# A change to a kernel

A Trainium2 kernel in raw Bass. Each change is traced through the code before it is run; then its result is given, and at the end why.

## The inputs

From the reference program:

~~~python
kernel_name = 'mk_recurrent_d1_jaxref_r8_0e30f8'
~~~

The reference program's inputs, by name, type and shape:

~~~text
L0_attn_x: float32 [4, 512, 256]
L0_attn_Wq: float32 [256, 128]
L0_attn_Wk: float32 [256, 128]
L0_attn_Wkg1: float32 [256, 16]
L0_attn_Wkg2: float32 [16, 128]
L0_attn_bkg2: float32 [128]
L0_attn_Wv: float32 [256, 256]
L0_attn_Wg: float32 [256, 256]
L0_attn_bg: float32 [256]
L0_attn_Wo: float32 [256, 256]
L0_attn_ln1_w: float32 [256]
L0_attn_ln2_w: float32 [256]
L0_attn_W1: float32 [256, 704]
L0_attn_W3: float32 [256, 704]
L0_attn_W2: float32 [704, 256]
L0_ffn_router_w: float32 [16, 256]
L0_ffn_expert_bias: float32 [16]
L0_ffn_gate_proj: float32 [16, 256, 224]
L0_ffn_up_proj: float32 [16, 256, 224]
L0_ffn_down_proj: float32 [16, 224, 256]
~~~

## The kernel

This version passes the check below. Parts that the changes do not touch are left out, as marked.

~~~python
from contextlib import ExitStack
import concourse.bass as bass
from concourse import mybir
F32 = mybir.dt.float32
F32R = mybir.dt.float32r
F16 = mybir.dt.float16
I32 = mybir.dt.int32
U32 = mybir.dt.uint32
ALU = mybir.AluOpType
ACT = mybir.ActivationFunctionType
AX = mybir.AxisListType
P = 128
# ... lines 13 to 15 left out
NEWTON = 3
def sem_chain(eng, sem, base, per=0, it=0, between=None):
    count = [base]
    def step(ins):
        if ins is None:
            return count[0]
        count[0] += 1
        ins.then_inc(sem, 1)
        if between:
            between()
        eng.wait_ge(sem, it * per + count[0])
        return count[0]
    return step
def build_block(nc, x, Wq, Wk, Wkg1, Wkg2, bkg2, Wv, Wg, bg, Wo, ln1_w, ln2_w, W1, W3, W2,
                router_w, expert_bias, gate_proj, up_proj, down_proj, out):
    B, L, D = x.shape
    T = B * L
    NT = T // P
    TPB = L // P
    KC = D // P
    E, _, I = gate_proj.shape
    F = W1.shape[1]
    QK = Wq.shape[1]
    R = Wkg1.shape[1]
    H = 16
    KD = QK // H
    HD = D // H
    DH = HD // KC
# ... lines 44 to 48 left out
    ROW = D + 2 + E
    SCALE_C, TOKEN_C, WEIGHT_C = D, D + 1, D + 2
    HK = I // 2
    IC = 2
    assert QK == P and D == 2 * P and B * H * KD * HD == 4 * P * HD and L == 512
    QC, KCOL, ZC, VC, GC = 0, QK, 2 * QK, 3 * QK, 3 * QK + D
    WA = 3 * QK + 2 * D
    FT = [(c * P, min(P, F - c * P)) for c in range((F + P - 1) // P)]
    NF = len(FT)
    FULL = F // P * P
    REST = F - FULL
    assert 2 * REST == P
    HP = [slice(0, P)] * (NF - 1) + [slice(REST, P)]
    xr = x.rearrange("b l d -> (b l) d").rearrange("(t p) d -> p t d", p=P)
    outr = out.rearrange("b l d -> (b l) d").rearrange("(t p) d -> p t d", p=P)
    v_dram = nc.dram_tensor("v_scratch", (B, HD, H, L), F32, kind="Internal").ap()
    rows_dram = nc.dram_tensor("rows_scratch", (SLOTS, ROW), F32, kind="Internal").ap()
    y_dram = [nc.dram_tensor(f"y_scratch{i}", (T + P, D), F32, kind="Internal").ap() for i in range(2)]
    with ExitStack() as ctx:
        def sem(name):
            return ctx.enter_context(nc.semaphore(name))
        def sb(name, shape, dt, scope=ctx):
            return scope.enter_context(nc.sbuf_tensor(name, shape, dt))
        xn = sb("xn", [P, NT, D], F32)
        ident = sb("ident", [P, P], F32)
        ident16 = sb("ident16", [P, P], F16)
# ... lines 75 to 78 left out
        sumk = sb("sumk", [P, 2 * P - H], F32)
# ... lines 80 to 97 left out
        att = ExitStack()
        q_sb = sb("q_sb", [P, T], F32, att)
        k_sb = sb("k_sb", [P, T], F32, att)
# ... lines 101 to 108 stand in the diff
        zexp = sb("zexp", [P, L], F32, pre1)
        zln = sb("zln", [P, L], F32, pre1)
        pre1.close()
        vrep = sb("vrep", [P, 2, 2, L], F32, att)
        kv = sb("kv", [P, 2, 2, L], F32, att)
        st = sb("st", [P, 2, 2, L], F32, att)
        qs = sb("qs", [P, 2, 2, L], F32, att)
        zrow_f = sb("zrow", [P, 2 * P + 32], F32, att)
# ... lines 117 to 150 stand in the diff
        lg = rsb("lg")
        mx = rsb("mx", (P, NT))
# ... lines 153 to 171 left out
        prod = rsb("prod")
        slot_f = rsb("slot_f", (P, TOP, NT))
# ... lines 174 to 183 stand in the diff
        w_gu = w_gu_f[:, :, :].bitcast(F16).rearrange("p e (a c n) -> p e a c n", a=2, c=KC)
# ... lines 185 to 198 stand in the diff
        mm_ps = ctx.enter_context(nc.psum_tensor("mm_ps", [P, 4, 512], F32))
        sum_ps = ctx.enter_context(nc.psum_tensor("sum_ps", [P, 2, 512], F32))
# ... lines 201 to 216 stand in the diff
        x_in = [sem(f"row_in{i}") for i in range(UN)]
        raw_in = [sem(f"raw_in{i}") for i in range(E // 2)]
        vr_in = [s["vr_in0"], s["vr_in1"]]
        vt_out = [s["vt_out0"], s["vt_out1"]]
        def rsqrt_seed(step, r, v, magic=RSQRT_MAGIC):
# ... lines 222 to 256 left out
        def triple(pe, out_ap, pairs):
            for n, (lhsT, rhs) in enumerate(pairs):
                last = nc.tensor.matmul(out_ap, lhsT, rhs, start=(n == 0), stop=(n == len(pairs) - 1))
            return last
        U = HD // 2
        TOK = lambda b: bass.ds(b * L, L)
        TILES = lambda b, i=0, n=TPB: bass.ds(b * TPB + i, n)
        pair_bc = lambda ap: ap.rearrange("p (a l) -> p a l", a=1).to_broadcast((P, 2, L))
        def wait(eng, sem_, value):
            if not isinstance(value, int) or value > 0:
                eng.wait_ge(sem_, value)
# ... lines 268 to 290 left out
        def _(sp):
            for c in range(B):
                sp.dma_start(xn[:, c * TPB:(c + 1) * TPB, :], xr[:, c * TPB:(c + 1) * TPB, :]).then_inc(xq[c], 16)
            for w, col in ((Wq, QC), (Wk, KCOL)):
                sp.dma_start(wa_raw[:, :, col:col + QK], w.rearrange("(c p) n -> p c n", p=P)).then_inc(s["wa_in"], 16)
            for w, col in ((Wv, VC), (Wg, GC)):
                sp.dma_start(wa_raw[:, :, col:col + D], w.rearrange("(c p) n -> p c n", p=P)).then_inc(s["wa_in"], 16)
            for i, w in enumerate((W1, W3)):
                w_rows = w.rearrange("(c p) n -> p c n", p=P)
                sp.dma_start(w13_raw[:, :, i * FULL:(i + 1) * FULL], w_rows[:, :, 0:FULL]).then_inc(s["w13_in"], 16)
# ... lines 301 to 311 stand in the diff
                for c in range(2):
                    sp.wait_ge(s["vt_ready"], b * 2 + (c + 1))
                    sp.dma_start(v_dram[bass.ds(b, 1), c * DH:(c + 1) * DH].rearrange("b d h l -> (b d h) l"),
                                 vt[:, c, :]).then_inc(vt_out[c], 16)
            def load_values(b, u):
                for j in range(2):
                    src = v_dram[bass.ds(b, 1), 2 * u + j].rearrange("b h l -> (b h) l")
# ... lines 319 to 329 left out
            for u in range(2, U):
                sp.wait_ge(s["kv_ready"], u + 1)
                load_values(0, u)
            with sp.Fori(1, B) as b:
                for u in range(U):
                    sp.wait_ge(s["kv_ready"], b * U + (u + 1))
                    load_values(b, u)
# ... lines 337 to 357 stand in the diff
            sp.dma_start(xback_f[:, :, :], xr).then_inc(s["xr_in"], 16)
            with sp.Fori(1, GROUPS) as g:
# ... lines 360 to 376 left out
        def _(pool):
# ... lines 378 to 410 left out
            for c in range(KC):
                raw = w13_raw[:, c, :]
# ... lines 413 to 427 stand in the diff
                for _, (t, j) in zip(range(n), scatters):
                    nc.gpsimd.indirect_dma_start(
                        rows_dram, bass.IndirectOffsetOnAxis(ap=slot_u[:, j, t:t + 1], axis=0),
                        rows[:, t, :], None).then_inc(s["scatter"], 16)
            pool.sem_inc(s["qs_ready"], 2)
            def step_fn(a, b, c, u):
                if a is not None:
                    pool.wait_ge(s["st_ready"], a * 2 * U + (2 * u + 6))
                    pool.wait_ge(s["gla_used"], a * U + (u + 1))
# ... lines 437 to 448 stand in the diff
            pool.sem_inc(s["y_slots"], UN)
            pool.wait_ge(s["y_zero"], 16 * U)
            def add_out(g, u):
                pool.wait_ge(s["ye_ready"], g * UN + (u + 3))
                wait(pool, y_out[u % 2], g * (16 * UN // 2) + 16 * (u // 2))
# ... lines 454 to 467 left out
        def _(act):
            chain = sem_chain(act, s["act_chain"], 0)
# ... lines 470 to 472 left out
            with nc.allow_non_contiguous_dma(reason="a few hundred numbers"):
# ... lines 474 to 477 left out
                act.dma_start(bz[:, :], strided(bkg2, 0, [[1, KD], [KD, H], [1, 1]])).then_inc(s["small_in"], 16)
                for c in range(KC):
                    act.dma_start(bgT[:, c:c + 1], strided(bg, c * DH, [[1, DH], [HD, H], [1, 1]])).then_inc(s["small_in"], 16)
                act.dma_start(eb[:, :], expert_bias.rearrange("(a e) -> a e", a=1).to_broadcast((P, E))).then_inc(s["small_in"], 16)
            nc.scalar.preload_act_table_set("natural_log_exp_and_others")
# ... lines 483 to 488 stand in the diff
            act.wait_ge(s["wz_ready"], 1)
            for c in range(KC):
                nc.scalar.activation(hk_view(w_a[:, 0, c, ZC:ZC + QK], False), hk_view(Zp[:, c, :], True), ACT.Copy,
                                     scale=ln1[:, c:c + 1]).then_inc(s["wprep_act"], 1)
# ... lines 493 to 495 left out
            act.sem_inc(s["evac_act"], 2)
# ... lines 497 to 505 left out
            def turn(b, more):
# ... lines 507 to 529 left out
                nc.scalar.activation(a_sb[:, bass.ds(b * L, L)], zls[:, :], ACT.Exp, scale=1.0 / NORMALIZER)\
                    .then_inc(s["a_ready"], 1)
            act.wait_ge(s["zero_row"], 1)
            for j in range(TPB):
                evac_rows(j, j)
# ... lines 535 to 540 stand in the diff
            nc.scalar.preload_act_table(ACT.Silu)
            act.sem_inc(s["oT_evac"], 2)
            act.wait_ge(s["lg_ready"], 1)
# ... lines 544 to 613 stand in the diff
            act.sem_inc(s["he_ready"], 2)
            act.sem_inc(s["ye_ready"], 2)
            def tile_silu(g, u):
                t = g * UN
                act.wait_ge(s["eg_ready"], t + (u + 3))
# ... lines 619 to 657 left out
        def _(dve):
# ... lines 659 to 662 left out
            dve.sem_inc(s["evac_dve"], 2)
            for c in range(B):
                dve.wait_ge(xq[c], 16)
                for t in range(c * TPB, (c + 1) * TPB):
                    nc.vector.bn_stats(bst[:, t, :], xn[:, t, :]).then_inc(s["stats"], 1)
# ... lines 668 to 670 left out
            dve.wait_ge(s["stats"], 2 * NT)
# ... lines 672 to 677 stand in the diff
            nc.vector.tensor_copy(wk1T[:, :, :], WK1p).then_inc(s["wk1_copied"], 1)
            dve.wait_ge(s["ln1k_ready"], 1)
            n = 0
            for c in range(KC):
                for (lo_ap, in_ap, scale), (hi_ap, _, _) in zip(wparts(c, 1), wparts(c, 0)):
# ... lines 683 to 714 left out
            with dve.Fori(0, B) as b:
                dve.wait_ge(s["zls_ready"], b + 1)
                dve.wait_ge(s["proj_ready"], b * 7 + 2)
                nc.vector.tensor_scalar(zb[:, :], M[1], bz[:, 0:1], None, ALU.add).then_inc(s["evac_dve"], 1)
# ... lines 719 to 723 left out
                    nc.vector.tensor_copy(vt[:, c, :], M[(3 + c) % 4]).then_inc(s["evac_dve"], 1)
                    dve.wait_ge(s["evac_dve"], b * 3 + (4 + c))
                    dve.sem_inc(s["vt_ready"], 1)
                dve.wait_ge(s["zln_ready"], b + 1)
                nc.vector.scalar_tensor_tensor(out=zls[:, :], in0=zb[:, :], scalar=0.0, in1=zln[:, :],
                                               op0=ALU.min, op1=ALU.subtract).then_inc(s["zls_ready"], 1)
            dve.sem_inc(s["kv_ready"], 2)
            dve.sem_inc(s["st_ready"], 4)
            def recurrence(a, u):
# ... lines 733 to 739 stand in the diff
                if isinstance(a, int) and a == 0 and u == 0:
# ... lines 741 to 748 stand in the diff
            dve.wait_ge(s["a_ready"], B)
            dve.wait_ge(s["prep_done"], 1)
            def first_recurrence():
                for u in range(U):
# ... lines 753 to 768 left out
            nc.vector.tensor_tensor(lg[:, :, :], LG, cb, ALU.mult).then_inc(s["lg_ready"], 1)
# ... lines 770 to 772 left out
            nc.vector.tensor_reduce(mx[:, :], lg[:, :, :], AX.X, ALU.max).then_inc(s["dve_max"], 1)
# ... lines 774 to 820 left out
            def name_tiles():
# ... lines 822 to 826 left out
                step(nc.vector.tensor_reduce(own1[:, :], owner[:, :, :], AX.X, ALU.add))
                nc.vector.tensor_scalar(tile_expert[:, 0:SLOT_TILES], own1[:, :], float(E - 1), None, ALU.min)\
                    .then_inc(s["tiles_named"], 1)
            for _ in first:
# ... lines 831 to 837 stand in the diff
                    dve.wait_ge(s["ewh_ready"], e + 1)
                    nc.vector.tensor_tensor(w_gu[:, e, 1, :, :], gu_raw[:, e + 1, :, :], w_gu[:, e, 0, :, :],
                                            ALU.subtract).then_inc(s["ew_ready"], 1)
            dve.sem_inc(s["xe_ready"], 2)
            def rows_out(g, u):
# ... lines 843 to 860 stand in the diff
                if a is not None and not (isinstance(a, int) and a == 0):
# ... lines 862 to 901 stand in the diff
                            xt = xn[:, TILES(b, 2 * i, 2), :].rearrange("p t d -> p (t d)")
                            nc.vector.tensor_tensor(xt, PS[i], xt, ALU.add).then_inc(s["xb_ready"], 1)
                    if u == 6:
                        chain = sem_chain(dve, s["row_dve"], 0, 2 + 3 * NEWTON, b)
                        dve.wait_ge(s["ms_ready"], b * 4 + 4)
                        chain(nc.vector.tensor_scalar(grow[0][:, :], grow[3][:, :], -0.5 / D, -0.5 * EPS, ALU.mult, ALU.add))
                        chain(rsqrt_seed(chain, grow[1][:, :], grow[0][:, :], NEG_HALF_MAGIC))
# ... lines 909 to 919 stand in the diff
                        gated(c, u)
                if b is not None and u == 4:
                    dve.wait_ge(s["gs_ready"], b + 1)
                    for i in range(2):
                        dve.wait_ge(s["tpb_ready"], b * 2 + (i + 1))
                        nc.vector.tensor_tensor(gs[:, i, :], PS[i], gs[:, i, :], ALU.mult).then_inc(s["og_ready"], 1)
                if c is not None:
                    if u == 7 and isinstance(c, int) and c == B - 1:
# ... lines 928 to 930 left out
                    if u == 7:
# ... lines 932 to 938 stand in the diff
            def hidden(g, u):
                dve.wait_ge(s["sl_ready"], g * UN + (u + 1))
                dve.wait_ge(s["ht_ready"], g * UN + (u + 1))
                nc.vector.scalar_tensor_tensor(out=h[:, u % 2, :], in0=M[u % 2][:, I:2 * I], scalar=X[:, u, SCALE_C:SCALE_C + 1],
# ... lines 943 to 964 left out
        def _(pe):
# ... lines 966 to 1014 left out
            pe.wait_ge(s["lg_ready"], 1)
            pe.wait_ge(s["evac_dve"], 3 * B + 2)
            pe.wait_ge(s["evac_act"], 4 * B + 2)
            pe.sem_inc(s["gla_used"], 2)
            pe.sem_inc(s["w2_ready"], 2)
# ... lines 1020 to 1030 stand in the diff
                pe.wait_ge(x_in[u], 16 * (g + 1))
                pe.wait_ge(s["xe_ready"], g * UN + (u + 1))
                for n in range(2 * KC):
                    last = nc.tensor.matmul(PS[u % 2][:, n * P:(n + 1) * P], X16[:, u, n * P:(n + 1) * P], ident16[:, :],
                                            start=True, stop=True)
# ... lines 1036 to 1060 stand in the diff
            def step_fn(a, b, c, u):
                if c is not None and u < NF:
                    gate_up_mlp(c, u)
                if a is not None and u > 0:
# ... lines 1065 to 1072 stand in the diff
                                t, kc = 2 * i + n // 2, n % 2
                                pe.wait_ge(s["oT_evac"], b * 2 + (kc + 3))
# ... lines 1075 to 1105 stand in the diff
                    read_out(a, u)
            turns(pe, step_fn)
# ... lines 1108 to 1110 left out
            pe.sem_inc(s["eg_ready"], 2)
# ... lines 1112 to 1176 left out
~~~

## The check

Each version is built for the chip and then run in the instruction-level simulator with its race detector on. The run must end, and the outputs must be finite and agree with the reference within bounds. A version can fail by a data race, a semaphore race, a deadlock, NaN or inf, wrong values, a read of memory that it has not written, or a refusal by the build. The simulator fills memory that was never written with NaN and refuses most reads of bytes that still belong to an earlier tile.

## Change 1, to the kernel above

~~~diff
--- before.py
+++ after.py
@@ -101,8 +101,6 @@
         a_sb = sb("a_sb", [P, T], F32, att)
         pre1 = ExitStack()
         w13_raw = sb("w13_raw", [P, KC, 2 * F], F32, pre1)
-        wo_raw = sb("wo_raw", [P, KC, D], F32, pre1)
-        w2_raw = sb("w2_raw", [P, NF, D], F32, pre1)
         vt = sb("vt", [P, 2, L], F32, pre1)
         zb = sb("zb", [P, L], F32, pre1)
         zabs = sb("zabs", [P, L], F32, pre1)
@@ -117,34 +115,20 @@
         zrow = zrow_f[:, 0:ROW]
         sb("fill1", [P, KC * 2 * I - 2 * P - 32], F32, att)
         g_sb = sb("g_sb", [P, KC, T], F32, att)
-        wo_h = sb("wo_h", [P, KC, D], F32R, att)
-        wo_l = sb("wo_l", [P, KC, D], F32R, att)
+        wo = sb("wo", [P, KC, D], F32, att)
         w13 = sb("w13", [P, 2, KC, 2 * F], F16, att)
-        w2_h = sb("w2_h", [P, NF, D], F32R, att)
-        w2_l = sb("w2_l", [P, NF, D], F32R, att)
-        rows = sb("rows", [P, NT, ROW], F32, att)
-        rows16 = rows[:, :, :].bitcast(F16)
+        w2 = sb("w2", [P, NF, D], F32, att)
         pre = ExitStack()
         w_a = sb("w_a", [P, 2, KC, WA], F16, pre)
-        anT = sb("anT", [P, 2, KC, T], F16, pre)
         wa_raw = sb("wa_raw", [P, KC, WA], F32, pre)
         wk2 = sb("wk2", [R, QK], F32, pre)
         wk1 = sb("wk1", [P, KC, R], F32, pre)
         wk1T = sb("wk1T", [R, KC, P], F32, pre)
         rw_raw = sb("rw_raw", [E, D], F32, pre)
         rw = sb("rw", [P, 2, KC, E], F16, pre)
+        wv_mean = sb("wv_mean", [P, KC, H], F32, pre)
         zls = sb("zls", [P, L], F32, pre)
         pre.close()
-        oT = sb("oT", [P, KC, L], F32, att)
-        ot = sb("ot", [P, TPB, D], F32, att)
-        on = sb("on", [P, TPB, D], F32, att)
-        gs = sb("gs", [P, KC, L], F32, att)
-        og_h = sb("og_h", [P, KC, L], F32R, att)
-        og_l = sb("og_l", [P, KC, L], F32R, att)
-        an2 = sb("an2", [P, TPB, 2, D], F16, att)
-        an2T = sb("an2T", [P, 2, KC, L], F16, att)
-        ghead = [sb(f"ghead{i}", [P, TPB * H], F32, att) for i in range(4)]
-        grow = [sb(f"grow{i}", [P, TPB], F32, att) for i in range(4)]
         rt = ExitStack()
         def rsb(name, shape=(P, NT, E), dt=F32):
             return sb(name, list(shape), dt, rt)
@@ -174,10 +158,22 @@
         owner = rsb("owner", (1, SLOT_TILES, E))
         own1 = rsb("own1", (1, SLOT_TILES))
         rt.close()
+        an2T = sb("an2T", [P, 2, KC, L], F16, att)
         sg = sb("sg", [P, 2, L], F32, att)
-        hf = sb("hf", [P, 2, L], F32, att)
-        h_h = sb("h_h", [P, NF, L], F32R, att)
-        h_l = sb("h_l", [P, NF, L], F32R, att)
+        h_mlp = sb("h_mlp", [P, NF, L], F32, att)
+        sb("fill_rt", [P, 640], F32, att)
+        rows = sb("rows", [P, NT, ROW], F32, att)
+        rows16 = rows[:, :, :].bitcast(F16)
+        pre2 = ExitStack()
+        anT = sb("anT", [P, 2, KC, T], F16, pre2)
+        pre2.close()
+        oT = sb("oT", [P, KC, L], F32, att)
+        on = sb("on", [P, TPB, D], F32, att)
+        sq = sb("sq", [P, TPB, D], F32, att)
+        gs = sb("gs", [P, KC, L], F32, att)
+        an2 = sb("an2", [P, TPB, D], F32, att)
+        ghead = [sb(f"ghead{i}", [P, TPB * H], F32, att) for i in range(3)]
+        grow = [sb(f"grow{i}", [P, TPB], F32, att) for i in range(4)]
         att.close()
         UN = 16
         w_gu_f = sb("w_gu", [P, E + 1, KC * 2 * I], F32)
@@ -185,14 +181,13 @@
         gu_raw = w_gu_f[:, :, :].rearrange("p e (c n) -> p e c n", c=KC)
         X = sb("X", [P, UN, ROW], F32)
         X16 = X[:, :, :].bitcast(F16)
-        sb("fill2", [P, KC * T + 2 * KC * D - UN * ROW], F32)
+        sb("fill2", [P, KC * T + KC * D - UN * ROW], F32)
         xT = sb("xT", [P, 2, 2, KC, P], F16)
         y = sb("y", [P, UN, D], F32)
         sl = sb("sl", [P, 2, I], F32)
         h = sb("h", [P, 2, I], F32)
         hT = sb("hT", [HK, 2, IC, P], F32)
         xback_f = sb("xback", [P, NT, D], F32)
-        sb("fill3", [P, 2 * KC * F + 2 * NF * D + NT * ROW - UN * D - 2 * KC * P - 4 * I - 2 * IC * P - NT * D], F32)
         wd = sb("wd", [HK, E, IC, D], F32)
         sum_f = w_gu_f[:, :, :].rearrange("p e n -> p (e n)")
         turn_ps = ctx.enter_context(nc.psum_tensor("turn_ps", [P, 2, 512], F32))
@@ -201,16 +196,17 @@
         PS = T0, T1 = [turn_ps[:, i, :] for i in range(2)]
         M = [mm_ps[:, i, :] for i in range(4)]
         O0, O1 = [sum_ps[:, i, :] for i in range(2)]
+        K_BANK, A_BANK = M[3], O1
+        NBANK = 3
         s = {n: sem(n) for n in """
             const_pool const_dve x_in0 x_in1 x_in2 x_in3 wa_in wz_in small_in stats rsq_seed rsq_done1 rsq_seed2
             rsq_done2 xn_ready anh_ready anl_ready wk1_t wk1_copied wz_ready rw_t wprep_act wprep_dve w13_in
             wo_in w2_in zero_fill tp_ready tp_evac proj_ready evac_act evac_dve zb_ready zln_ready zls_ready
             a_ready logits_ready dve_chain pool_chain act_chain exp_ready m16_ready cum_ready route_ready ex_in
-            scatter zero_row ln1k_ready cscale dve_max vt_ready vt_out0 vt_out1 prep_done lg_ready vr_in0 vr_in1
-            kv_ready st_ready qs_ready gla_used oT_evac pool_turn act_turn tpo_ready ot_ready oc_ready sq_ready
-            head_dve on_ready on_part tpb_ready gs_ready og_ready ogh_ready ogl_ready wo_ready xb_ready ms_ready
-            row_dve row_rstd an2h_ready an2l_ready tpn_ready an2T_evac gu_ready sg_ready hf_ready hh_ready
-            hl_ready w2_ready xc_ready y_zero ew_ready ewh_ready wd_in xt_ready xe_ready eg_ready sl_ready
+            scatter zero_row ln1k_ready cscale wv_mean wv_ready dve_max vt_ready vt_out0 vt_out1 prep_done lg_ready vr_in0 vr_in1
+            k_bank a_bank kv_ready st_ready qs_ready gla_used oT_evac pool_turn act_turn tpo_ready sq_ready
+            head_dve on_ready tpb_ready gs_ready og_ready wo_ready xb_ready ms_ready
+            row_dve row_rstd an2_ready tpn_ready an2hi_ready an2lo_ready gu_ready sg_ready hf_ready w2_ready xc_ready y_zero ew_ready ewh_ready wd_in xt_ready xe_ready eg_ready sl_ready
             hm_ready ht_ready he_ready dn_ready ye_ready y_out0 y_out1 y_slots act_turn3 xr_in ysum_ready
             silu_ready tile_chain tiles_named fin_mul out_ready out_done""".split()}
         y_out = [s["y_out0"], s["y_out1"]]
@@ -301,11 +297,11 @@
                 sp.dma_start(w13_raw[:, :, 2 * FULL + i * REST:2 * FULL + (i + 1) * REST],
                              w_rows[:, :, FULL:F]).then_inc(s["w13_in"], 16)
             for c in range(KC):
-                sp.dma_start(wo_raw[:, c, :], bass.AP(tensor=Wo.tensor, offset=Wo.offset + c * DH * D,
+                sp.dma_start(wo[:, c, :], bass.AP(tensor=Wo.tensor, offset=Wo.offset + c * DH * D,
                                                       ap=[[D, DH], [HD * D, H], [1, D]])).then_inc(s["wo_in"], 16)
             nfull = F // P
-            sp.dma_start(w2_raw[:, 0:nfull, :], W2[0:nfull * P].rearrange("(c p) n -> p c n", p=P)).then_inc(s["w2_in"], 16)
-            sp.dma_start(w2_raw[HP[-1], nfull, :], W2[nfull * P:F]).then_inc(s["w2_in"], 16)
+            sp.dma_start(w2[:, 0:nfull, :], W2[0:nfull * P].rearrange("(c p) n -> p c n", p=P)).then_inc(s["w2_in"], 16)
+            sp.dma_start(w2[HP[-1], nfull, :], W2[nfull * P:F]).then_inc(s["w2_in"], 16)
             sp.sem_inc(vt_out[0], 16)
             sp.sem_inc(vt_out[1], 16)
             def store_values(b):
@@ -337,21 +333,22 @@
             sp.wait_ge(s["gla_used"], U * B + 2)
             sp.wait_ge(s["zero_fill"], 16 * NT)
             sp.wait_ge(s["y_zero"], 16 * U)
-            for e in range(E):
-                wait(sp, s["ew_ready"], e - 3)
+            def load_gate_up(e):
                 for i, w in enumerate((gate_proj, up_proj)):
                     sp.dma_start(gu_raw[:, e + 1, :, i * I:(i + 1) * I],
                                  w[e].rearrange("(c p) n -> p c n", p=P)).then_inc(raw_in[e // 2], 16)
+            for e in range(E):
+                load_gate_up(e)
             def load_down(e0, e1):
                 sp.dma_start(wd[:, e0:e1, :, :].rearrange("p e i d -> p (e i) d"),
                              down_proj[e0:e1].rearrange("e (i p) d -> p (e i) d", p=HK)).then_inc(s["wd_in"], 16)
             def load_rows(g, u):
                 sp.dma_start(X[:, u, :], rows_dram[bass.ds((g * UN + u) * P, P), :]).then_inc(x_in[u], 16)
-            sp.wait_ge(s["tpn_ready"], 4 * B)
-            load_down(0, E - 2)
+            sp.wait_ge(s["tpn_ready"], KC * B)
             sp.wait_ge(s["scatter"], 16 * NT * TOP)
             for u in range(UN):
                 load_rows(0, u)
+            load_down(0, E - 2)
             sp.wait_ge(s["gu_ready"], 2 * NF * B)
             load_down(E - 2, E)
             attention_over(sp)
@@ -413,15 +410,6 @@
                 step(nc.gpsimd.tensor_scalar(raw, raw, ln2[:, c:c + 1], 1.0, ALU.mult, ALU.mult))
                 step(nc.gpsimd.tensor_scalar(w13[:, 0, c, :], raw, 1.0, 1.0, ALU.mult, ALU.mult))
                 step(nc.gpsimd.tensor_tensor(w13[:, 1, c, :], raw, w13[:, 0, c, :], ALU.subtract))
-            pool.wait_ge(s["wo_in"], 16 * KC)
-            pool.wait_ge(s["w2_in"], 32)
-            nf = F // P
-            parts = [(wo_raw[:, :, :], wo_h[:, :, :], wo_l[:, :, :]),
-                     (w2_raw[:, 0:nf, :], w2_h[:, 0:nf, :], w2_l[:, 0:nf, :]),
-                     (w2_raw[HP[-1], nf, :], w2_h[HP[-1], nf, :], w2_l[HP[-1], nf, :])]
-            for raw, hi, lo in parts:
-                step(nc.gpsimd.tensor_scalar(hi, raw, 1.0, 1.0, ALU.mult, ALU.mult))
-                step(nc.gpsimd.tensor_tensor(lo, raw, hi.bitcast(F32), ALU.subtract))
             pool.sem_inc(s["prep_done"], 1)
             scatters = iter([(t, j) for t in range(NT) for j in range(TOP)])
             def scatter(n):
@@ -437,12 +425,12 @@
                     pool.sem_inc(s["pool_turn"], 1)
                     nc.gpsimd.tensor_tensor(qs[:, u % 2, :, :], st[:, u % 2, :, :], pair_bc(q_sb[:, TOK(a)]),
                                             ALU.mult).then_inc(s["qs_ready"], 1)
-                if isinstance(b, int) and b == 0 and u == 0:
+                if b == 0 and u == 0:
                     pool.wait_ge(s["route_ready"], 1)
                     pool.wait_ge(s["zero_fill"], 16 * NT)
                     pool.wait_ge(s["anl_ready"], NT)
                 if b is not None:
-                    scatter(3)
+                    scatter(2)
             turns(pool, step_fn)
             pool.wait_ge(s["pool_turn"], U * B)
             pool.wait_ge(s["scatter"], 16 * NT * TOP)
@@ -483,6 +471,7 @@
             act.wait_ge(s["wa_in"], 64)
             act.wait_ge(s["small_in"], 16 * NSMALL)
             act.wait_ge(s["ln1k_ready"], 1)
+            act.wait_ge(s["wv_ready"], 1)
             for c in range(KC):
                 for out_ap, in_ap, scale in wparts(c, 0):
                     nc.scalar.activation(out_ap, in_ap, ACT.Copy, scale=scale).then_inc(s["wprep_act"], 1)
@@ -535,6 +524,14 @@
             with act.Fori(0, B - 1) as b:
                 turn(b, True)
             turn(B - 1, False)
+            def fill_bank(bank, src, a, ready):
+                nc.scalar.activation(bank, src[:, TOK(a)], ACT.Copy).then_inc(s[ready], 1)
+            act.wait_ge(s["evac_act"], 4 * B + 2)
+            act.wait_ge(s["evac_dve"], 3 * B + 2)
+            fill_bank(K_BANK, k_sb, 0, "k_bank")
+            act.wait_ge(s["a_ready"], B)
+            act.wait_ge(s["lg_ready"], 1)
+            fill_bank(A_BANK, a_sb, 0, "a_bank")
             act.wait_ge(s["ex_in"], 1)
             nc.scalar.activation(ex[:, :, :], prod[:, :, :], ACT.Exp).then_inc(s["exp_ready"], 1)
             act.wait_ge(s["exp_ready"], 1)
@@ -544,70 +541,59 @@
             def gate_silu(c, m):
                 act.wait_ge(s["gu_ready"], c * 2 * NF + (2 * m + 1))
                 act.wait_ge(s["hf_ready"], c * NF + (m + 1))
-                nc.scalar.activation(sg[HP[m], m % 2, :], M[2 * (m % 2)][0:FT[m][1], :], ACT.Silu).then_inc(s["sg_ready"], 1)
-            def high_h(c, m):
-                act.wait_ge(s["hf_ready"], c * NF + (m + 3))
-                wait(act, s["w2_ready"], c * 2 + 1)
-                nc.scalar.activation(h_h[HP[m], m, :], hf[HP[m], m % 2, :], ACT.Copy).then_inc(s["hh_ready"], 1)
+                nc.scalar.activation(sg[HP[m], m % 2, :], M[2 * m % NBANK][0:FT[m][1], :], ACT.Silu).then_inc(s["sg_ready"], 1)
             def step_fn(a, b, c, u):
-                if isinstance(b, int) and b == 0:
+                if b == 0:
                     half, n = u % (U // 2), -(-(NT + 1) // (U // 2))
                     zero(y_dram[u // (U // 2)][half * n * P:min((half + 1) * n, NT + 1) * P], "y_zero")
                 if c is not None and u < NF:
                     gate_silu(c, u)
                 if b is not None:
                     if u == 0:
-                        wait(act, s["on_ready"], b)
+                        wait(act, s["on_ready"], b * 2)
                         for i in range(2):
                             act.wait_ge(s["tpo_ready"], b * 2 + (i + 1))
                             nc.scalar.activation(
-                                ot[:, 2 * i:2 * i + 2, :].rearrange("p t (h d) -> p t d h", d=HD),
-                                PS[i].rearrange("p (t d h) -> p t d h", t=2, d=HD), ACT.Copy).then_inc(s["ot_ready"], 1)
-                    if u == 1:
-                        wait(act, s["tpb_ready"], b * 2)
-                        act.wait_ge(s["oc_ready"], b + 1)
-                        nc.scalar.activation(on[:, :, :], ot[:, :, :], ACT.Square).then_inc(s["sq_ready"], 1)
+                                sq[:, 2 * i:2 * i + 2, :].rearrange("p t (h d) -> p t d h", d=HD),
+                                PS[i].rearrange("p (t d h) -> p t d h", t=2, d=HD), ACT.Square).then_inc(s["sq_ready"], 1)
                     if u == 2:
-                        wait(act, s["ogl_ready"], b * 2)
+                        wait(act, s["wo_ready"], b * 2)
                         act.sem_inc(s["act_turn"], 1)
                         nc.scalar.activation(gs[:, :, :], g_sb[:, :, TOK(b)], ACT.Silu).then_inc(s["gs_ready"], 1)
-                    if u == 4:
-                        wait(act, s["wo_ready"], b * 2)
-                        for i in range(2):
-                            act.wait_ge(s["og_ready"], b * 2 + (i + 1))
-                            nc.scalar.activation(og_h[:, i, :], gs[:, i, :], ACT.Copy).then_inc(s["ogh_ready"], 1)
                     if u == 6:
                         for t in range(TPB):
                             if t % 2 == 0:
                                 act.wait_ge(s["xb_ready"], b * 2 + (t // 2 + 1))
                                 act.sem_inc(s["act_turn"], 1)
-                            nc.scalar.activation(ot[:, t, :], xn[:, TILES(b, t, 1), :].rearrange("p a d -> p (a d)"), ACT.Square,
+                            nc.scalar.activation(on[:, t, :], xn[:, TILES(b, t, 1), :].rearrange("p a d -> p (a d)"), ACT.Square,
                                                  accum_out=grow[3][:, t:t + 1]).then_inc(s["ms_ready"], 1)
                     if u == 7:
                         act.wait_ge(s["row_rstd"], b + 1)
-                        wait(act, s["tpn_ready"], b * 4)
+                        wait(act, s["tpn_ready"], b * KC)
                         act.sem_inc(s["act_turn"], 1)
                         for t in range(TPB):
-                            nc.scalar.activation(an2[:, t, 0, :], xn[:, TILES(b, t, 1), :].rearrange("p a d -> p (a d)"), ACT.Copy,
-                                                 scale=grow[1][:, t:t + 1]).then_inc(s["an2h_ready"], 1)
-                    if u == 7:
-                        for part in range(2):
-                            for i in range(KC):
-                                act.wait_ge(s["tpn_ready"], b * 4 + (part * 2 + i + 1))
-                                if part == 0 and i == 0:
-                                    wait(act, s["gu_ready"], b * 2 * NF)
-                                nc.scalar.activation(an2T[:, part, i, :], PS[i], ACT.Copy).then_inc(s["an2T_evac"], 1)
+                            nc.scalar.activation(an2[:, t, :], xn[:, TILES(b, t, 1), :].rearrange("p a d -> p (a d)"), ACT.Copy,
+                                                 scale=grow[1][:, t:t + 1]).then_inc(s["an2_ready"], 1)
+                if a is not None and u == U - 1 and a + 1 < B:
+                    act.wait_ge(s["kv_ready"], (a + 1) * U + 2)
+                    fill_bank(K_BANK, k_sb, a + 1, "k_bank")
+                    act.wait_ge(s["st_ready"], (a + 1) * 2 * U + 4)
+                    fill_bank(A_BANK, a_sb, a + 1, "a_bank")
+                if b is not None and u == 7:
+                    for i in range(KC):
+                        act.wait_ge(s["tpn_ready"], b * KC + (i + 1))
+                        if i == 0:
+                            wait(act, s["gu_ready"], b * 2 * NF)
+                        nc.scalar.activation(an2T[:, 0, i, :], PS[i], ACT.Copy).then_inc(s["an2hi_ready"], 1)
                 if a is not None and u in (4, 7):
                     half = u == 7
                     act.wait_ge(s["gla_used"], a * U + (2 + (8 if half else 4)))
                     wait(act, s["tpo_ready"], a * 2)
-                    nc.scalar.activation(oT[:, int(half), :], sum_ps[:, int(half), :], ACT.Copy).then_inc(s["oT_evac"], 1)
+                    nc.scalar.activation(oT[:, int(half), :], O0, ACT.Copy).then_inc(s["oT_evac"], 1)
                 for e in experts_at(c, u):
                     act.wait_ge(raw_in[e // 2], 64)
                     wait(act, s["ew_ready"], e)
                     nc.scalar.activation(w_gu[:, e, 0, :, :], gu_raw[:, e + 1, :, :], ACT.Copy).then_inc(s["ewh_ready"], 1)
-                if c is not None and u < NF:
-                    high_h(c, u)
             turns(act, step_fn)
             act.wait_ge(s["act_turn"], 4 * B)
             attention_over(act)
@@ -672,6 +658,15 @@
             mean, var = mv[:, :, 0], mv[:, :, 1]
             step(nc.vector.tensor_scalar(rs_v[:, 0, :], var, EPS, None, ALU.add))
             rsqrt_seed(step, rstd[:, :], rs_v[:, 0, :]).then_inc(s["rsq_seed"], 1)
+            dve.wait_ge(s["wa_in"], 64)
+            wv = wa_raw[:, :, VC:VC + D].rearrange("p c (h d) -> p c h d", d=HD)
+            nc.vector.tensor_reduce(wv_mean[:, :, :], wv, AX.X, ALU.add).then_inc(s["wv_mean"], 1)
+            dve.wait_ge(s["wv_mean"], 1)
+            nc.vector.tensor_scalar(wv_mean[:, :, :], wv_mean[:, :, :], -1.0 / HD, None, ALU.mult).then_inc(s["wv_mean"], 1)
+            dve.wait_ge(s["wv_mean"], 2)
+            nc.vector.tensor_tensor(wv, wv, wv_mean[:, :, :].rearrange("p c (h a) -> p c h a", a=1)
+                                    .to_broadcast((P, KC, H, HD)), ALU.add).then_inc(s["wv_ready"], 1)
+            dve.wait_ge(s["wv_ready"], 1)
             dve.wait_ge(s["small_in"], 16 * NSMALL)
             nc.vector.tensor_scalar(ln1k[:, :], ln1[:, :], KS, None, ALU.mult).then_inc(s["ln1k_ready"], 1)
             dve.wait_ge(s["wk1_t"], 1)
@@ -733,7 +728,9 @@
                 r = u % 2
                 dve.wait_ge(vr_in[r], a * 16 * U + 32 * (u // 2 + 1))
                 dve.wait_ge(s["st_ready"], a * 2 * U + (2 * u + 2))
-                nc.vector.tensor_tensor(kv[:, r, :, :], vrep[:, r, :, :], pair_bc(k_sb[:, TOK(a)]),
+                if u == 0:
+                    dve.wait_ge(s["k_bank"], a + 1)
+                nc.vector.tensor_tensor(kv[:, r, :, :], vrep[:, r, :, :], pair_bc(K_BANK),
                                         ALU.mult).then_inc(s["kv_ready"], 1)
                 yield
                 dve.wait_ge(s["kv_ready"], a * U + (u + 3))
@@ -741,8 +738,10 @@
                     for c in range(2):
                         dve.wait_ge(vt_out[c], 16 * (B + 1))
                 dve.wait_ge(s["qs_ready"], a * U + (u + 1))
+                if u == 0:
+                    dve.wait_ge(s["a_bank"], a + 1)
                 for j in range(2):
-                    nc.vector.tensor_tensor_scan(st[:, r, j, :], a_sb[:, TOK(a)], kv[:, r, j, :], 0.0,
+                    nc.vector.tensor_tensor_scan(st[:, r, j, :], A_BANK, kv[:, r, j, :], 0.0,
                                                  ALU.mult, ALU.add).then_inc(s["st_ready"], 1)
                     if j == 0:
                         yield
@@ -831,7 +830,6 @@
                 pass
             dve.wait_ge(s["route_ready"], 1)
             dve.sem_inc(s["hf_ready"], 2)
-            dve.sem_inc(s["hl_ready"], 2)
             dve.sem_inc(s["xc_ready"], 2)
             def split_low(c, u):
                 for e in experts_at(c, u - 1):
@@ -843,18 +841,13 @@
                 dve.wait_ge(s["xt_ready"], g * UN + (u + 1))
                 wait(dve, s["eg_ready"], g * UN + (u + 1) if not (isinstance(g, int) and g == 0 and u < 2) else 0)
                 nc.vector.tensor_copy(xT[:, u % 2, :, :, :].rearrange("p a c n -> p (a c n)"), PS[u % 2]).then_inc(s["xe_ready"], 1)
-            def low_h(c, m):
-                dve.wait_ge(s["hh_ready"], c * NF + (m + 1))
-                nc.vector.tensor_tensor(h_l[HP[m], m, :], hf[HP[m], m % 2, :], h_h[HP[m], m, :].bitcast(F32),
-                                        ALU.subtract).then_inc(s["hl_ready"], 1)
             def gated(c, m):
-                if m:
-                    low_h(c, m - 1)
-                up = M[2 * (m % 2) + 1] if m < NF - 1 else M[2 * (m % 2)]
+                up = M[(2 * m + 1) % NBANK] if m < NF - 1 else M[2 * m % NBANK]
                 dve.wait_ge(s["sg_ready"], c * NF + (m + 1))
                 dve.wait_ge(s["gu_ready"], c * 2 * NF + (2 * m + 2))
-                dve.wait_ge(s["hl_ready"], c * NF + (m + 1))
-                nc.vector.tensor_tensor(hf[HP[m], m % 2, :], up[HP[m], :], sg[HP[m], m % 2, :],
+                if m == 0:
+                    dve.wait_ge(s["w2_ready"], c * 2 + 2)
+                nc.vector.tensor_tensor(h_mlp[HP[m], m, :], up[HP[m], :], sg[HP[m], m % 2, :],
                                         ALU.mult).then_inc(s["hf_ready"], 1)
             AHEAD = {0: (0, 1), 1: (2,), 2: (3,), 3: ()}
             def step_fn(a, b, c, u):
@@ -862,40 +855,24 @@
                     for ahead in AHEAD.get(u, (u,)):
                         for _ in recurrence(a, ahead):
                             pass
-                if c is not None and u == NF:
-                    low_h(c, NF - 1)
-                if isinstance(b, int) and b == 0 and u == 0:
+                if b == 0 and u == 0:
                     name_tiles()
                 if b is not None:
-                    if u == 1:
-                        chain = sem_chain(dve, s["head_dve"], 0, 6 + 3 * NEWTON, b)
-                        dve.wait_ge(s["ot_ready"], b * 2 + 2)
-                        ot_h = ot[:, :, :].rearrange("p t (h d) -> p (t h) d", d=HD)
-                        chain(nc.vector.tensor_reduce(ghead[3][:, :], ot_h, AX.X, ALU.add))
-                        chain(nc.vector.tensor_scalar(ghead[3][:, :], ghead[3][:, :], 1.0 / HD, None, ALU.mult))
-                        nc.vector.tensor_tensor(ot_h, ot_h,
-                                                ghead[3][:, :].rearrange("p (g a) -> p g a", a=1).to_broadcast((P, TPB * H, HD)),
-                                                ALU.subtract).then_inc(s["oc_ready"], 1)
                     if u == 2:
-                        chain = sem_chain(dve, s["head_dve"], 2, 6 + 3 * NEWTON, b)
-                        dve.wait_ge(s["sq_ready"], b + 1)
-                        chain(nc.vector.tensor_reduce(ghead[0][:, :], on[:, :, :].rearrange("p t (h d) -> p (t h) d", d=HD),
+                        chain = sem_chain(dve, s["head_dve"], 0, 4 + 3 * NEWTON, b)
+                        dve.wait_ge(s["sq_ready"], b * 2 + 2)
+                        chain(nc.vector.tensor_reduce(ghead[0][:, :], sq[:, :, :].rearrange("p t (h d) -> p (t h) d", d=HD),
                                                       AX.X, ALU.add))
                         chain(nc.vector.tensor_scalar(ghead[0][:, :], ghead[0][:, :], -0.5 / HD, -0.5 * EPS, ALU.mult, ALU.add))
                         chain(rsqrt_seed(chain, ghead[1][:, :], ghead[0][:, :], NEG_HALF_MAGIC))
                         chain(rsqrt_newton_neg(chain, ghead[1][:, :], ghead[0][:, :], ghead[2][:, :]))
                     if u == 3:
-                        for t in range(TPB):
+                        for i in range(2):
                             nc.vector.tensor_tensor(
-                                on[:, t, :].rearrange("p (d h) -> p h d", d=HD), ot[:, t, :].rearrange("p (h d) -> p h d", d=HD),
-                                ghead[1][:, t * H:(t + 1) * H].rearrange("p (h a) -> p h a", a=1).to_broadcast((P, H, HD)),
-                                ALU.mult).then_inc(s["on_ready"] if t == TPB - 1 else s["on_part"], 1)
-                        dve.wait_ge(s["on_part"], b * (TPB - 1) + (TPB - 1))
-                    if u == 5:
-                        for i in range(2):
-                            dve.wait_ge(s["ogh_ready"], b * 2 + (i + 1))
-                            nc.vector.tensor_tensor(og_l[:, i, :], gs[:, i, :], og_h[:, i, :].bitcast(F32),
-                                                    ALU.subtract).then_inc(s["ogl_ready"], 1)
+                                on[:, 2 * i:2 * i + 2, :].rearrange("p t (d h) -> p t d h", d=HD),
+                                PS[i].rearrange("p (t d h) -> p t d h", t=2, d=HD),
+                                ghead[1][:, 2 * i * H:(2 * i + 2) * H].rearrange("p (t a h) -> p t a h", t=2, a=1)
+                                .to_broadcast((P, 2, HD, H)), ALU.mult).then_inc(s["on_ready"], 1)
                     if u == 6:
                         for i in range(2):
                             dve.wait_ge(s["wo_ready"], b * 2 + (i + 1))
@@ -909,11 +886,10 @@
                         rsqrt_newton_neg(chain, grow[1][:, :], grow[0][:, :], grow[2][:, :])\
                             .then_inc(s["row_rstd"], 1)
                     if u == 7:
-                        for t in range(TPB):
-                            dve.wait_ge(s["an2h_ready"], b * 4 + (t + 1))
-                            nc.vector.scalar_tensor_tensor(
-                                out=an2[:, t, 1, :], in0=xn[:, TILES(b, t, 1), :].rearrange("p a d -> p (a d)"), scalar=grow[1][:, t:t + 1],
-                                in1=an2[:, t, 0, :], op0=ALU.mult, op1=ALU.subtract).then_inc(s["an2l_ready"], 1)
+                        for i in range(KC):
+                            dve.wait_ge(s["an2hi_ready"], b * KC + (i + 1))
+                            nc.vector.tensor_tensor(an2T[:, 1, i, :], PS[i], an2T[:, 0, i, :],
+                                                    ALU.subtract).then_inc(s["an2lo_ready"], 1)
                 if c is not None:
                     split_low(c, u)
                     if u < NF:
@@ -932,7 +908,7 @@
                         for i in range(2):
                             dve.wait_ge(s["w2_ready"], c * 2 + (i + 3))
                             xt = xn[:, TILES(c, 2 * i, 2), :].rearrange("p t d -> p (t d)")
-                            nc.vector.tensor_tensor(xt, M[i], xt, ALU.add).then_inc(s["xc_ready"], 1)
+                            nc.vector.tensor_tensor(xt, M[(2 * NF - 1 + i) % NBANK], xt, ALU.add).then_inc(s["xc_ready"], 1)
             turns(dve, step_fn)
             attention_over(dve)
             dve.sem_inc(s["hm_ready"], 2)
@@ -1020,11 +996,11 @@
             def read_out(a, u):
                 pe.wait_ge(s["qs_ready"], a * U + (u + 3))
                 if u % 4 == 0:
-                    pe.wait_ge(s["oT_evac"], a * 2 + (u // 4 + 1))
+                    pe.wait_ge(s["oT_evac"], a * 2 + (u // 4 + 2))
                 for j in range(2):
                     dd = (2 * u + j) % DH
                     off = P - H - dd * H
-                    last = nc.tensor.matmul(sum_ps[:, u // 4, :], sumk[:, off:off + P], qs[:, u % 2, j, :],
+                    last = nc.tensor.matmul(O0, sumk[:, off:off + P], qs[:, u % 2, j, :],
                                             start=(dd == 0), stop=(dd == DH - 1))
                 last.then_inc(s["gla_used"], 1)
             def transpose_rows(g, u):
@@ -1036,25 +1012,26 @@
                 last.then_inc(s["xt_ready"], 1)
             def w2_products(c, u):
                 if isinstance(c, int) and c == B - 1 and u == 6:
-                    pe.wait_ge(s["an2T_evac"], 4 * B)
+                    pe.wait_ge(s["an2lo_ready"], KC * B)
                     transpose_rows(0, 0)
                     transpose_rows(0, 1)
-                pe.wait_ge(s["hl_ready"], c * NF + (NF + 2))
+                pe.wait_ge(s["hf_ready"], c * NF + (NF + 2))
                 for t in (2 * (u - NF), 2 * (u - NF) + 1):
-                    last = triple(pe, M[u - NF][:, (t % 2) * D:(t % 2 + 1) * D],
-                                  [(h[HP[m], m, t * P:(t + 1) * P], w[HP[m], m, :])
-                                   for m in range(NF)
-                                   for h, w in ((h_h, w2_h), (h_h, w2_l), (h_l, w2_h))])
+                    last = triple(pe, M[(2 * NF - 1 + u - NF) % NBANK][:, (t % 2) * D:(t % 2 + 1) * D],
+                                  [(h_mlp[HP[m], m, t * P:(t + 1) * P], w2[HP[m], m, :]) for m in range(NF)])
                 last.then_inc(s["w2_ready"], 1)
             def gate_up_mlp(c, m):
                 if m == 0:
-                    pe.wait_ge(s["an2T_evac"], c * 4 + 4)
+                    pe.wait_ge(s["an2lo_ready"], c * KC + KC)
                     pe.wait_ge(s["xc_ready"], c * 2 + 2)
-                pe.wait_ge(s["hf_ready"], c * NF + (m + 1))
                 last = m == NF - 1
                 for i in range(1 if last else 2):
+                    if i == 0:
+                        pe.wait_ge(s["hf_ready"], c * NF + (m + 1))
+                    else:
+                        wait(pe, s["sg_ready"], c * NF + m)
                     col = 2 * FULL if last else i * FULL + m * P
-                    triple(pe, M[2 * (m % 2) + i],
+                    triple(pe, M[(2 * m + i) % NBANK],
                            [(w13[:, wl, kc, col:col + P], an2T[:, hl, kc, :])
                             for kc in range(KC) for hl, wl in ((0, 0), (0, 1), (1, 0))])\
                         .then_inc(s["gu_ready"], 2 if last else 1)
@@ -1065,8 +1042,8 @@
                     read_out(a, u - 1)
                 if b is not None:
                     if u == 0:
-                        wait(pe, s["an2T_evac"], b * 4)
-                        if isinstance(b, int) and b == 0:
+                        wait(pe, s["an2lo_ready"], b * KC)
+                        if b == 0:
                             pe.wait_ge(s["route_ready"], 1)
                         for i in range(2):
                             for n in range(4):
@@ -1075,31 +1052,30 @@
                                 last = nc.tensor.transpose(PS[i][:, n * P:(n + 1) * P], oT[:, kc, t * P:(t + 1) * P], ident[:, :])
                             last.then_inc(s["tpo_ready"], 1)
                     if u == 4:
-                        pe.wait_ge(s["on_ready"], b + 1)
+                        pe.wait_ge(s["on_ready"], b * 2 + 2)
                         for i in range(2):
                             for t in range(TPB):
                                 last = nc.tensor.transpose(PS[i][:, t * P:(t + 1) * P], on[:, t, i * P:(i + 1) * P], ident[:, :])
                             last.then_inc(s["tpb_ready"], 1)
                     if u == 5:
-                        pe.wait_ge(s["ogl_ready"], b * 2 + 2)
+                        pe.wait_ge(s["og_ready"], b * 2 + 2)
+                        if b == 0:
+                            pe.wait_ge(s["wo_in"], 16 * KC)
+                            pe.wait_ge(s["w2_in"], 32)
                         for t in range(TPB):
                             last = triple(pe, PS[t // 2][:, (t % 2) * D:(t % 2 + 1) * D],
-                                          [(og[:, kc, t * P:(t + 1) * P], wo[:, kc, :])
-                                           for kc in range(KC) for og, wo in ((og_h, wo_h), (og_h, wo_l), (og_l, wo_h))])
+                                          [(gs[:, kc, t * P:(t + 1) * P], wo[:, kc, :]) for kc in range(KC)])
                             if t % 2:
                                 last.then_inc(s["wo_ready"], 1)
                     if u == 7:
                         if c is not None:
                             w2_products(c, u)
-                        pe.wait_ge(s["an2l_ready"], b * 4 + 4)
-                        for part in range(2):
+                        for t in range(TPB):
+                            pe.wait_ge(s["an2_ready"], b * 4 + (t + 1))
                             for i in range(KC):
-                                if part:
-                                    pe.wait_ge(s["an2T_evac"], b * 4 + (i + 1))
-                                for t in range(TPB):
-                                    last = nc.tensor.matmul(PS[i][:, t * P:(t + 1) * P], an2[:, t, part, i * P:(i + 1) * P],
-                                                            ident16[:, :], start=True, stop=True)
-                                last.then_inc(s["tpn_ready"], 1)
+                                last = nc.tensor.transpose(PS[i][:, t * P:(t + 1) * P], an2[:, t, i * P:(i + 1) * P], ident[:, :])
+                                if t == TPB - 1:
+                                    last.then_inc(s["tpn_ready"], 1)
                 if c is not None and (u == 6 or u == 7 and b is None):
                     w2_products(c, u)
                 if a is not None and u == U - 1:
~~~

### Trace

1. The hunks in order.
- Allocation: `wo_raw`/`w2_raw` leave `pre1`; `wo`, `w2`, `h_mlp` become single F32. `rows` moves behind `fill_rt`, `anT` goes to `pre2`. `wv_mean`, `sq` are new, `ot`, `hf`, `og_*` are gone.
- `fill2` shrinks, `fill3` is gone.
- `K_BANK = M[3]`, `A_BANK = O1`, `NBANK = 3`; new semaphores.
- SP: direct loads of `wo`, `w2`; no `ew_ready` throttle; `load_down` moves after `load_rows`.
- Pool: splits removed, `scatter(2)`.
- ACT: `wv_ready` wait, bank fills, squares from PS into `sq`, `an2`, `an2T` high part, `oT` from O0.
- DVE: Wv centring, recurrence reads the banks, `on` from PS, low part of `an2T`, `gated` into `h_mlp`.
- PE: O0 for both halves, three rotating MLP banks, plain F32 products, F32 transposes.

2. Sizes. `16 * U` for `y_zero` and the `NT + 1` tiling fit B=4, NT=16. Continuity of `zrow`+`fill1` with the slots gives E*I=3584, so E=16, I=224, slot 3584 B. F=704 and NF=6 are assumed from `2 * REST == P`, HD=16 and `u == 6` following the NF steps.

3. Layout in floats from the start of `w13`: w13 0-2816, w2 to 4352, an2T to 5376, sg to 6400, h_mlp to 9472, fill_rt to 10112, rows to 14496 (16*274), anT/oT/on/sq/gs to 18592, an2 to 19616. Does `pre` reach `rows`? w_a 1792, wa_raw 1792 and the rest about 1200 give about 4800, below the 5760 available. The sizes in `rt` are partly left out; `fill_rt` appears sized for them.

4. Expert layout: xT 0-512, y to 4608, sl 5056, h 5504, hT 6016, xback 6016-10112, wd 10112-18304. X plus `fill2` is 4608 floats, equal to g_sb plus wo; fill2 is 224, positive. X reaches into `wo`: last use is the u=5 product of b=3, and `sp.wait_ge(s["tpn_ready"], KC * B)` follows it in PE order. First `load_down` covers rows, oT, on and part of sq; `scatter` and tpn waits cover their readers. `xback` now lies on sg and h_mlp; `attention_over(sp)` stands before its DMA, but its body is left out.

5. `pre1` shrinks. Offsets after `a_sb`: w13_raw 0-2816, vt 2816-3840, z buffers to 5888. kv is 2048-4096, st from 4096. Before, vt was 4864-5888, inside st, and the wait `dve.wait_ge(vt_out[c], 16 * (B + 1))` precedes the first scan. Now kv[:,0] (2048-3072) touches vt[:,0], and that write precedes the wait. Is the last vt store complete? The kv write waits on `vr_in`, whose load is issued by SP after the stores; whether SP waits for all of `vt_out` before load_values(0, 0) is in the left-out lines. Issue order on the queue would not be enough by the Trainium skill's DMA page, so a completion wait must stand there. Some wait on vt_out is required for `v_dram` to be readable; whether it covers b=3 is not visible. This stays an open risk. The z buffers close on `a_ready` B.

6. Wv centring: DVE waits `wa_in` 64, reduces over d, scales by -1/HD, adds. The recurrence is linear in v and q, k, a do not depend on d, so the mean of o over d is zero; the removed centring is replaced. ACT splits wait `wv_ready`; the DVE parts follow its own wait. wv_mean has counts 1, 2, both waited.

7. Banks. DVE `kv` takes vrep from SBUF and K_BANK from PSUM; the scan takes A_BANK and SBUF kv. One PSUM input each, legal. First fill of K waits evac counts 4B+2 and 3B+2; A waits `lg_ready`. Next fill for a+1: `kv_ready` (a+1)*8+2 with base 2 means all 8 products of a done; `st_ready` (a+1)*16+4 with base 4 means all 16 scans done. Does this stall? DVE does recurrence(a,7) first at u=7; its scan needs qs(5), which needs read_out(3), run at PE step 4. No cycle. Whether any first scan precedes `lg_ready` on DVE is in left-out lines; the generator is consumed after it in the printed part.

8. O0 for both halves. Base `oT_evac` 2. a=0: u=0 waits 2, u=4 waits 3, the ACT evacuation at u=4, which waits gla_used 6 (four read-outs). a=1, u=0 waits 4, after the u=7 evacuation. In turn 0 ACT waits for `ex_in` first; can DVE stall in its first recurrence? scan 7 needs qs(5), hence only read_out(3), so read_out(4) is not needed. Closed.

9. MLP banks by index n%3. m=0: 0,1; m=1: 2,0; m=2: 1,2; m=5: 1; w2: 2,0. Gate m reuses index 2m-3, the up of m-2; `hf_ready` c*6+m+1 with base 2 proves gated(m-2). Up m reuses 2m-2, the gate of m-1; `sg_ready` c*6+m proves it read. w2 banks: `hf_ready` c*6+8 proves all six. Next c, m=0 waits `xc_ready` 2c+2, base 2. K_BANK index 3 is never touched. h_mlp is rewritten after `w2_ready` c*2+2, base 2: the previous products are finished.

10. Head norm. ACT squares PS into sq with (d h) to (h d); DVE reduces over d, counts 4+3*NEWTON, two fewer for two steps removed. `on` is read from PS, ghead in (t h) order broadcast over d. PE overwrites PS at u=4 after `on_ready` 2b+2. sq is rewritten after `on_ready` 2b. `on` as ACT scratch at u=6 comes after xb, hence after the transposes; DVE rewrites it after it waited `ms_ready`.

11. an2: `an2_ready` b*4+t+1; tpn increments once per i at t=3, total KC per b. ACT copies PS[i], then DVE subtracts after `an2hi_ready`; the two engines are on different banks at any moment. PE waits `an2lo_ready` b*KC before PS reuse at u=0. an2T[0] waits `gu_ready` b*12, and each c adds 5*2+2=12.

12. SP and Pool. gu_raw[e+1] loads fill separate slots; ACT writes slot e only after `ew_ready` e, so expert e-1's raw data is consumed. scatter(2) gives 16 per turn, 64 in all, enough for TOP up to 4. Does `a + 1 < B` or `b == 0` meet a loop register? `turns` is left out, but a Python iterator of scatters in its body indicates unrolled turns.

13. Operands: all new matmuls and transposes have F32 on both sides; an2T low is written to SBUF as F16. wo and w2 loads are waited by PE at b == 0, u=5, before any product of either.

14. No fault is shown in the printed lines. The riskiest new access is the first kv write over vt (step 5), then xback over h_mlp, closed only if `attention_over` waits for the w2 products. Bank rotation and fills close by `sg_ready`, `kv_ready` and `st_ready`. The forecast is a pass, with a data race as the main alternative.

Verdict before the run: it passes the check (chance of passing: 66 in 100).

### Result

The version failed with a data race.

~~~text
RaceCondition: Single-core race (core 0)
WRITE(kv) without proper synchronization with prior op READ(vt) that updates vt_out0 to 80, but this WRITE only waited on vt_out0 >= 64. The prior op is SDMA packets on HWDGE queue of SP (qSPDynamicHW) engines 0,1,2,3,4,5,6,7,8,9,10,11,12,13,14,15 (#26 on engine 0).
Prior Instruction I-102 :  SP DMACopy wait:S[vt_ready]>=7 out=[dt.float32@v_scratch_set+393216:[[512, 128], [1, 512]]] in=[dt.float32@vt_set:[[1024, 128], [1, 512]]] queue=qSPDynamicHW mode=Copy oob_is_err=True cce_op=AluOpType.bypass single_packet=False ant_dge_precooked=True  update:S[vt_out0]+=16
Current Instruction I-3261 : DVE TensorTensor wait:S[k_bank]>=1 out=[dt.float32@kv_set:[[2048, 128], [1, 1024]]] in=[dt.float32@vrep_set:[[2048, 128], [1, 1024]], dt.float32@mm_ps_set+1536:[[2048, 128], [0, 2], [1, 512]]] op=AluOpType.mult  update:S[kv_ready]++1
~~~

## Trying a fix

Step 5 found it. The message's READ is the last turn's `vt[:, 0, :]` store, raising `vt_out0` to 80; the first `kv` WRITE waited only on 64. The existing `16 * (B + 1)` waits cover both halves but stand after that product, so they must precede it.

~~~diff
--- before.py
+++ after.py
@@ -731,11 +731,11 @@
                 if u == 0:
                     dve.wait_ge(s["k_bank"], a + 1)
+                if isinstance(a, int) and a == 0 and u == 0:
+                    for c in range(2):
+                        dve.wait_ge(vt_out[c], 16 * (B + 1))
                 nc.vector.tensor_tensor(kv[:, r, :, :], vrep[:, r, :, :], pair_bc(K_BANK),
                                         ALU.mult).then_inc(s["kv_ready"], 1)
                 yield
                 dve.wait_ge(s["kv_ready"], a * U + (u + 3))
-                if isinstance(a, int) and a == 0 and u == 0:
-                    for c in range(2):
-                        dve.wait_ge(vt_out[c], 16 * (B + 1))
                 dve.wait_ge(s["qs_ready"], a * U + (u + 1))
                 if u == 0:
~~~

Both halves of `vt` have been stored before any `kv` write, and DVE's program order carries this to the second `kv` slot and the scans. SP issues the stores without needing a `kv` product, so the earlier wait should close no cycle. The counts and layout stay the same. The remaining risk is a fault that this early race hid, chiefly in the overlays of `rt` on `w_a` and `wa_raw`, or of `xback` on `h_mlp`, where left-out lines decide. A pass is more likely than not. Chance of passing: 73 in 100.

The patched version passed the check.

The pass confirms that the wait for both stores now stands early enough, and the race is cured. The first product gives up its overlap with the last `vt` stores. It needs only the wait on `vt_out[0]`; `vt[:, 1]` lies under the second `kv` slot, so its wait comes slightly earlier than needed. That SP needs no `kv` product for these stores rested partly on left-out lines. The patched version was not run on a chip.

## Why change 1 failed

An engine may overwrite bytes that a DMA reads only when those reads are ordered before its write. Here the wait for the store's full completion count, the 80 of the message, gives that order; by the Trainium skill's DMA page a smaller count does not tell which bytes have moved. Before the change, `wo_raw` (512 floats) and `w2_raw` (1536) kept `vt` inside `st`, behind the existing wait. A chip has the same unordered overwrite and could store wrong v values.

The trace in hindsight. Step 5 reached the exact pair: "kv[:,0] (2048-3072) touches vt[:,0], and that write precedes the wait". It then left this as "an open risk", leaning on an SP wait that would have to cover batch 3, and step 14 wrote "No fault is shown in the printed lines". Step 5 also stated that the load behind `vr_in` is issued by SP "after the stores". No printed line shows that for batch 3, since the calls of `load_values(0, u)` for u = 0 and 1 are left out. Its "Issue order on the queue would not be enough" holds here: within one ring a later packet's write comes after an earlier packet's read, so a load issued after the last store and spread over all of that store's rings would have covered the reads of `vt`, but the source of this load leads with a broadcast of `KD` = 8 copies, which by the DMA page confines it to at most 8 engines, against the store's 16.

Printed code spoke against that hope. `load_values(0, u)` reads only batch 0 of `v_dram`, so its own purpose does not require the last store. The DVE code carries its own wait for that store just before the first scan, which would be needless if the first `vr_in` already implied it. The overlap should have carried the forecast.

The second worry, `xback` over `h_mlp`, stands unchanged in the patched version, whose check raised nothing there.

To carry over. When tensors are removed from a reused scope, recompute which later tensor each survivor now lies under, and check that the existing completion wait stands before the first write of that tensor on the shared bytes, not of the one it used to overlap.
